# A change to a kernel

A Trainium2 kernel in raw Bass. Each change is traced through the code before it is run; then its result is given, and at the end why.

## The inputs

The reference program's inputs, by name, type and shape:

~~~text
x: float32 [64, 128, 256]
ctx_1024: float32 [64, 128, 256]
g_xattn: float32 [2]
g_ffn: float32 [2]
L0_ffn_w1: float32 [1024, 256]
L0_ffn_conv_w: float32 [1024, 1, 3]
L0_ffn_conv_b: float32 [1024]
L0_ffn_w2: float32 [256, 1024]
L1_xattn_Wq: float32 [256, 256]
L1_xattn_Wk: float32 [256, 256]
L1_xattn_Wv: float32 [256, 256]
L1_ffn_gate_weight: float32 [8, 256]
L1_ffn_e_score_correction_bias: float32 [8]
L1_ffn_gate_proj: float32 [8, 128, 256]
L1_ffn_up_proj: float32 [8, 128, 256]
L1_ffn_down_proj: float32 [8, 256, 128]
~~~

## The kernel

This version passes the check below. Parts that the changes do not touch are left out, as marked.

~~~python
from contextlib import ExitStack
import concourse.bass as bass
from concourse import mybir
F32 = mybir.dt.float32
F16 = mybir.dt.float16
ALU = mybir.AluOpType
ACT = mybir.ActivationFunctionType
AX = mybir.AxisListType
P = 128
TILES = 64
D = 256
DC = D // P
HEADS = 16
DH = D // HEADS
SLOT = 4 * DH
VW = 2 * DH
HG = 4
NG = HEADS // HG
PAIRS = HEADS // 2
UNROLL = 8
HID = 1024
HC = HID // P
GT = 4
# ... lines 24 to 28 left out
WS = 32.0
XS = 64.0
LN_EPS = 1e-5
MAGIC = 12582912.0
def reach(engine, semaphore, value):
    if isinstance(value, int) and value <= 0:
        return
    engine.wait_ge(semaphore, value)
# ... lines 37 to 41 left out
            step(j * period + u, u)
    for i in range(count, count + tail):
        step(i, i % period)
def head_of(g, k):
    return 8 * (g // 2) + 2 * k + g % 2, g % 2
def inside(t, count):
# ... lines 48 to 78 stand in the diff
            pool.wait_ge(const_made, 1)
            nc.gpsimd.affine_select(out=m.ident32[:, :], in_=m.ident32[:, :], pattern=[[-1, P]], compare_op=ALU.is_equal,
                                    fill=0.0, base=0, channel_multiplier=1).then_inc(const_made, 1)
            pool.wait_ge(const_made, 2)
# ... lines 83 to 100 stand in the diff
            def _(sp):
# ... lines 102 to 126 stand in the diff
        hi = ctx.enter_context(nc.sbuf_tensor("proj_hi", [P, 3, DC, D], F16))
        lo = ctx.enter_context(nc.sbuf_tensor("proj_lo", [P, 3, DC, D], F16))
        loaded, hi_ok, lo_ok, turned, copied = (sem(f"proj_{n}") for n in ("loaded", "hi_ok", "lo_ok", "turned", "copied"))
        def start_loads(sp):
            for n, name in enumerate(("L1_xattn_Wq", "L1_xattn_Wk", "L1_xattn_Wv")):
                sp.dma_start(raw[:, n, :, :], io[name].rearrange("(c p) d -> p c d", p=P)).then_inc(loaded, 16)
        deviation_stage(nc, m, sem, "deviation", start_loads)
        block = ctx.enter_context(nc.Block())
        @block.vector
        def _(dve):
            dve.wait_ge(loaded, 48)
            dve.wait_ge(hi_ok, 1)
            nc.vector.scalar_tensor_tensor(out=lo[:], in0=raw[:], scalar=WS, in1=hi[:], op0=ALU.mult, op1=ALU.subtract).then_inc(lo_ok, 1)
            for n in range(4):
                dve.wait_ge(turned, n + 1)
                dst = (w_hi, w_lo)[n // 2][:, n % 2, :]
                nc.vector.tensor_copy(dst, psum[n % 2][:, 0:6 * P]).then_inc(copied, 1)
            dve.wait_ge(copied, 4)
        @block.scalar
        def _(act):
            act.wait_ge(loaded, 48)
            nc.scalar.activation(hi[:], raw[:], ACT.Copy, scale=WS).then_inc(hi_ok, 1)
        @block.gpsimd
        def _(pool):
            make_spread(pool)
        @block.tensor
        def _(pe):
            for n in range(4):
                pe.wait_ge((hi_ok, lo_ok)[n // 2], 1)
                reach(pe, copied, n - 1)
                src = (hi, lo)[n // 2]
                for k in range(6):
                    last = nc.tensor.transpose(psum[n % 2][:, k * P:(k + 1) * P],
                                               src[:, k // 2, k % 2, (n % 2) * P:(n % 2 + 1) * P], m.ident16[:, :])
                last.then_inc(turned, 1)
# ... lines 162 to 165 left out
        def _(sp):
            sp.nop()
def attention_stage(nc, io, m, layer, sem_scope):
    L = layer
    scale = WS if layer else 1.0
    TL, SL, EL, VL = (n + L for n in (1, 2, 3, 4))
    FL, last_lag = VL + 1, VL + 2
    head = UNROLL * (-(-last_lag // UNROLL))
    with ExitStack() as ctx:
        held = []
        ctx.callback(recycle, nc, held)
        def sem(name):
            held.append(nc.alloc_semaphore(f"a{layer}_{name}"))
            return held[-1]
        def sb(name, shape, dt):
            return ctx.enter_context(nc.sbuf_tensor(f"a{layer}_{name}", shape, dt))
        def bank(name, dt=F32):
            return ctx.enter_context(nc.psum_tensor(f"a{layer}_{name}", [P, 2048 // (4 if dt == F32 else 2)], dt))
        def banks(name):
            return ctx.enter_context(nc.psum_tensor(f"a{layer}_{name}", [P, 2 * HG * P], F32))
        if layer:
            turn = q_bank = k_bank = bank("turn", F16)
        else:
            q_bank, k_bank = bank("turn0", F16), bank("turn1", F16)
# ... lines 190 to 192 left out
        def make_spread(pool):
            nc.gpsimd.memset(spread[:], scale * scale).then_inc(spread_made, 1)
            pool.wait_ge(spread_made, 1)
            nc.gpsimd.affine_select(out=spread[:], in_=spread[:], pattern=[[-1, PAIRS], [0, P]],
                                    compare_op=ALU.is_equal, fill=0.0, base=0, channel_multiplier=1).then_inc(spread_made, 1)
            pool.wait_ge(spread_made, 2)
            nc.gpsimd.affine_select(out=spread[:], in_=spread[:], pattern=[[-1, PAIRS], [0, P]],
                                    compare_op=ALU.not_equal, fill=scale * scale, base=-SLOT, channel_multiplier=1).then_inc(spread_made, 1)
            pool.wait_ge(spread_made, 3)
        if layer:
# ... lines 203 to 210 stand in the diff
        else:
            out_t = bank("out_t")
        KR, VR = 2, (4 if layer else UNROLL)
        q_stack = sb("q_stack", [P, 2, HEADS, 4, DH], F16)
        k_stack = sb("k_stack", [P, KR, HEADS, 4, DH], F16)
        q_turned = sb("q_turned", [P, 4, HEADS // 2, P], F16)
        k_turned = sb("k_turned", [P, 4, HEADS // 2, P], F16)
        normed = sb("normed", [P, 2, D], F32)
        v_pad = sb("v_pad", [P, VR, HEADS, VW], F32)
        exp32 = sb("exp32", [P, 2, NG, HG * P], F32)
        out_t_sb = sb("out_t_sb", [P, NG, P], F32)
        maxes = sb("maxes", [P, HEADS], F32)
        neg_max = sb("neg_max", [P, 2, 2, SLOT], F16)
        neg_max_t = sb("neg_max_t", [P, 2, P], F16)
        rsum = sb("rsum", [P, HEADS], F32)
# ... lines 226 to 231 stand in the diff
        q_turn, k_turn, m_turn = sem("q_turn"), sem("k_turn"), sem("m_turn")
        q_copied, k_copied, m_copied = sem("q_copied"), sem("k_copied"), sem("m_copied")
        scores_ok, max_ok, neg_ok = sem("scores_ok"), sem("max_ok"), sem("neg_ok")
        scores_t_ok, exp_ok, v_ok = sem("scores_t_ok"), sem("exp_ok"), sem("v_ok")
        values_ok, evicted, out_ok, rsum_ok, out_read, fin_ok = (sem(n) for n in (
            "values_ok", "evicted", "out_ok", "rsum_ok", "out_read", "fin_ok"))
# ... lines 238 to 259 stand in the diff
                def _(sp):
                    sp.wait_ge(cl_ok, 3 * EXPERTS)
                    load_experts(nc, sp, io, m)
            heads = lambda ap: ap.rearrange("p (h d) -> p h d", h=HEADS)
            twice = lambda ap: ap.rearrange("p (h a d) -> p h a d", h=HEADS, a=1).broadcast_to([P, HEADS, 2, DH])
            block_of = lambda g: 2 * (g % 2) + g // 2
# ... lines 266 to 268 left out
            def _(pe):
# ... lines 270 to 273 left out
                def do_scores(t, u, p):
                    if p == 0:
                        reach(pe, q_copied, t + 1)
                        reach(pe, k_copied, t + 1)
                    reach(pe, max_ok, t * 2 + p)
                    for k in range(HG):
                        for half in range(2):
                            h, _ = head_of(2 * p + half, k)
                            r = SLOT * half
                            last = nc.tensor.matmul(score[:, column(half, k)], q_turned[r:r + SLOT, u % 4, h // 2, :],
                                                    k_turned[r:r + SLOT, u % 4, h // 2, :], start=True, stop=True)
                    last.then_inc(scores_ok, 1)
                def do_scores_t(t, u, p):
# ... lines 287 to 301 left out
                def do_values(t, u):
# ... lines 303 to 313 left out
                    last.then_inc(values_ok, 1)
                def turn_out(t):
                    reach(pe, evicted, t + 1)
                    if not layer:
                        reach(pe, out_read, t)
                    for n in range(NG):
                        last = nc.tensor.transpose(out[:, n * P:(n + 1) * P], out_t_sb[:, n, :], m.ident32[:, :])
                    last.then_inc(out_ok, 1)
                def turn_stack(dst, stack, signal):
                    for n in range(PAIRS):
# ... lines 324 to 329 stand in the diff
                        reach(pe, nl_ok, t + 1)
                        reach(pe, cl_ok, t + 1)
                        reach(pe, k_copied, t - 1)
                        for n in range(4 * DC):
                            last = nc.tensor.transpose(turn[:, n * P:(n + 1) * P],
                                                       split[:, u % 2, n // DC, (n % DC) * P:(n % DC + 1) * P], m.ident16[:, :])
                        last.then_inc(s_turn, 1)
                    def project(dst, first, cols, u, source, signal):
                        for n, (part, w) in enumerate(parts):
                            for c in range(DC):
                                last = nc.tensor.matmul(dst[:, 0:cols], split_t[:, u % 2, (part + source) * DC + c, :],
                                                        w[:, c, first:first + cols], start=(n == 0 and c == 0), stop=(n == 2 and c == DC - 1))
                        last.then_inc(signal, 1)
                def step(i, u):
# ... lines 344 to 361 stand in the diff
                            reach(pe, s_copied, i)
                        elif not layer:
                            reach(pe, q_copied, i - TL)
# ... lines 365 to 392 stand in the diff
            @block.vector
            def _(dve):
                def take_max(t, p):
# ... lines 396 to 401 stand in the diff
                    uT, uS, uE, uF = ((u - lag) % UNROLL for lag in (TL, SL, EL, FL))
                    if run_exps:
                        reach(dve, m_turn, i - (EL - 1))
                        nc.vector.tensor_copy(neg_max_t[:, uE % 2, :], neg_turned).then_inc(m_copied, 1)
                    if run_project:
                        reach(dve, s_turn, i)
                        reach(dve, kv_proj, i - 2)
                        nc.vector.tensor_copy(split_t[:, (u - 1) % 2, :, :], turn[:, :].rearrange("p (n k) -> p n k", k=P)).then_inc(s_copied, 1)
                    if run_scores:
                        reach(dve, neg_ok, i - SL)
                        take_max(i - SL, 0)
                    if run_turn:
                        reach(dve, q_turn, i - (TL - 1))
                        nc.vector.tensor_copy(q_turned[:, uT % 4, :, :], q_bank[:, :].rearrange("p (n k) -> p n k", k=P)).then_inc(q_copied, 1)
                    if layer and inside(i - 2, TILES):
# ... lines 417 to 457 stand in the diff
                        nc.vector.bn_stats(m.stats[:, t, :], m.x[:, t, :])
                run_steps(dve, step, UNROLL, head, TILES, last_lag)
            @block.scalar
            def _(act):
                nc.scalar.preload_act_table(ACT.Exp)
                def do_exp(t, u, p):
                    reach(act, scores_t_ok, t * 2 + (p + 1))
                    if p == 0:
                        reach(act, values_ok, t - 1)
                    nc.scalar.activation(exp32[:, u % 2, 2 * p:2 * p + 2, :], score_t[:, :].rearrange("p (g n) -> p g n", g=2), ACT.Exp,
                                         scale=DH ** -0.5 / (scale * scale)).then_inc(exp_ok, 1)
# ... lines 469 to 481 stand in the diff
                            reach(act, k_turn, i - 1)
                            nc.scalar.activation(k_stack[:, u % KR, :, 0:3:2, :], twice(m.ctx[:, i, :]), ACT.Copy).then_inc(kh_ok, 1)
                    if layer and inside(i - 1, TILES):
# ... lines 485 to 502 stand in the diff
                        nc.scalar.activation(k_stack[:, (u - 1) % 2, :, 0:3:2, :], twice(kv_ps[:, 0:D]), ACT.Relu).then_inc(kh_ok, 1)
                    if inside(i - VL, TILES):
                        t = i - VL
# ... lines 506 to 511 stand in the diff
                def step(i, u):
                    if inside(i, TILES):
                        if layer:
                            reach(pool, ch_ok, i + 1)
                            nc.gpsimd.tensor_tensor(split[:, u % 2, 3, :], m.ctx[:, i, :], split[:, u % 2, 1, :],
                                                    ALU.subtract).then_inc(cl_ok, 1)
                        else:
                            reach(pool, kh_ok, i + 1)
                            nc.gpsimd.tensor_tensor(k_stack[:, u % KR, :, 1, :], heads(m.ctx[:, i, :]), k_stack[:, u % KR, :, 0, :],
                                                    ALU.subtract).then_inc(kl_ok, 1)
                            nc.gpsimd.tensor_tensor(v_pad[:, u % VR, :, 0:DH], heads(m.ctx[:, i, :]),
                                                    gate[:, 0:1, None].broadcast_to([P, HEADS, DH]), ALU.mult).then_inc(v_ok, 1)
                            reach(pool, qh_ok, i + 1)
# ... lines 525 to 530 stand in the diff
                    if inside(i - FL, TILES):
                        t = i - FL
                        reach(pool, out_read, t + 1)
                        nc.gpsimd.tensor_tensor(m.x[:, t, :], m.x[:, t, :], mixed[:, (u - FL) % 2, :], ALU.add).then_inc(fin_ok, 1)
                run_steps(pool, step, UNROLL, head, TILES, last_lag)
def bitnet_stage(nc, io, m):
    lag, head = 3, 4
    with ExitStack() as ctx:
        def sem(name):
            return ctx.enter_context(nc.semaphore(f"b_{name}"))
        def sb(name, shape, dt=F32):
            return ctx.enter_context(nc.sbuf_tensor(f"b_{name}", shape, dt))
        def bank(name, dt=F32):
            return ctx.enter_context(nc.psum_tensor(f"b_{name}", [P, 2048 // (4 if dt == F32 else 2)], dt))
# ... lines 545 to 555 left out
        with ExitStack() as prep:
            raw = [prep.enter_context(nc.sbuf_tensor(f"b_raw{n}", [P, 2048], F32)) for n in range(2)]
# ... lines 558 to 563 left out
            def start_loads(sp):
                sp.dma_start(raw[0][:].rearrange("p (c d) -> p c d", c=HC), io["L0_ffn_w1"].rearrange("(c p) d -> p c d", p=P)).then_inc(w1_in, 16)
                sp.dma_start(raw[1][:].rearrange("p (c d) -> p c d", c=DC), io["L0_ffn_w2"].rearrange("(c p) d -> p c d", p=P)).then_inc(w_in, 16)
                with nc.allow_non_contiguous_dma(reason="small"):
                    sp.dma_start(taps[:], io["L0_ffn_conv_w"].rearrange("(c p) a k -> p c (a k)", p=P)).then_inc(taps_in, 16)
                    sp.dma_start(conv_b[:], io["L0_ffn_conv_b"].rearrange("(c p) -> p c", p=P)).then_inc(taps_in, 16)
            deviation_stage(nc, m, sem, "deviation", start_loads)
# ... lines 571 to 614 left out
        normed = sb("normed", [P, GT, D])
# ... lines 616 to 633 left out
        with nc.Block() as block:
# ... lines 635 to 789 left out
            def _(act):
                nc.scalar.preload_act_table(ACT.Silu)
                def split(j):
# ... lines 793 to 795 left out
                def step(j, u):
                    for c in range(HC + 3):
                        if c < HC and inside(j - 1, GROUPS):
# ... lines 799 to 803 left out
                            nc.scalar.activation(hidden[:, (u - 1) % 2, c, :], hid[c % 2][:, :], ACT.Identity, scale=taps[:, c, 1:2],
                                                 bias=conv_b[:, c:c + 1])
# ... lines 806 to 851 left out
def expert_stage(nc, io, m):
    lag, head = 2, 2
    with ExitStack() as ctx:
        def sem(name):
            return ctx.enter_context(nc.semaphore(f"e_{name}"))
        def sb(name, shape, dt=F32):
            return ctx.enter_context(nc.sbuf_tensor(f"e_{name}", shape, dt))
        def bank(name, dt=F32):
            return ctx.enter_context(nc.psum_tensor(f"e_{name}", [P, 2048 // (4 if dt == F32 else 2)], dt))
# ... lines 861 to 863 left out
        wt = {name: sb(f"{name}_t", [P, 2, DC, EXPERTS * P], F16) for name in ("gate", "up")}
        down_t = sb("down_t", [P, 2, EXPERTS, D], F16)
        router = sb("router", [P, 2, DC, EXPERTS], F16)
        bias = m.router_bias
# ... lines 868 to 871 left out
        with ExitStack() as prep:
            raw, raw_r, loaded = m.expert_raw, m.router_raw, m.expert_loaded
# ... lines 874 to 900 left out
            def _(act):
                for n in range(4):
                    if n < 3:
                        act.wait_ge(loaded[n], 16 if n < 2 else 32)
                        nc.scalar.activation(hi[n][:], raw[n], ACT.Copy, scale=WS).then_inc(hi_made, 1)
                    for c in range(DC if n else 0):
                        act.wait_ge(hi_turned, 2 * (n - 1) + c + 1)
                        dst, blocks = turned_to(n - 1, 0, c)
                        nc.scalar.activation(dst, blocks(turn[c][:, :]), ACT.Copy).then_inc(hi_copied, 1)
                act.wait_ge(hi_copied, 6)
# ... lines 911 to 931 left out
            def _(pe):
                for n in range(3):
                    for part, (made, turned, copied, dst, src) in enumerate((
                            (hi_made, hi_turned, hi_copied, turn, hi), (lo_made, lo_turned, lo_copied, turn_lo, lo))):
                        pe.wait_ge(made, n + 1)
                        for c in range(DC):
                            reach(pe, copied, 2 * n + c - 1)
                            for e in range(EXPERTS):
                                last = nc.tensor.transpose(dst[c][:, e * P:(e + 1) * P], src[n][:, e, c * P:(c + 1) * P], m.ident16[:, :])
                            last.then_inc(turned, 1)
        normed = sb("normed", [P, GT, D])
# ... lines 943 to 963 left out
        with nc.Block() as block:
            @block.sync
            def _(sp):
                view = io["out"].rearrange("b s d -> s b d")
                def step(j, u):
                    if inside(j - 2, GROUPS):
                        t = j - 2
                        reach(sp, fin_ok, t + 1)
                        sp.dma_start(view[:, (t * GT):(t * GT) + GT, :] if isinstance(t, int) else view[:, bass.ds(t * GT, GT), :],
                                     m.x[:, (t * GT):(t * GT) + GT, :] if isinstance(t, int) else m.x[:, bass.ds(t * GT, GT), :]).then_inc(stored, 16)
                run_steps(sp, step, 2, head, GROUPS, lag)
                sp.wait_ge(stored, 16 * GROUPS)
# ... lines 976 to 1049 left out
            def _(dve):
# ... lines 1051 to 1064 left out
                def route(j, piece):
# ... lines 1066 to 1070 left out
                    def ranks(values, count, above, equal, before, rank):
                        theirs = values[:, :, None, :].broadcast_to([P, GT, count, count])
                        own = values[:, :, :, None].broadcast_to([P, GT, count, count])
                        first = before[:, None, :, :].broadcast_to([P, GT, count, count])
# ... lines 1075 to 1132 left out
            def _(act):
                nc.scalar.preload_act_table(ACT.Sigmoid)
                def step(j, u):
# ... lines 1136 to 1139 left out
                    for e in range(EXPERTS):
# ... lines 1141 to 1145 left out
                        if inside(j - 1, GROUPS):
                            reach(act, act3_ok, n + 1)
                            reach(act, down_ok, n - 1)
                            nc.scalar.activation(a_parts[:, e % 2, 0, :], act3[:, e % 2, :], ACT.Copy).then_inc(ahi_ok, 1)
# ... lines 1150 to 1155 left out
            def _(pool):
                def step(j, u):
                    if inside(j, GROUPS):
                        reach(pool, hi_ok, j + 1)
                        nc.gpsimd.tensor_tensor(n_parts[:, 1, :, :], normed[:], n_parts[:, 0, :, :], ALU.subtract).then_inc(lo_ok, 1)
                    for e in range(EXPERTS):
                        if inside(j - 1, GROUPS):
                            reach(pool, ahi_ok, (j - 1) * EXPERTS + (e + 1))
                            nc.gpsimd.tensor_tensor(a_parts[:, e % 2, 1, :], act3[:, e % 2, :], a_parts[:, e % 2, 0, :],
                                                    ALU.subtract).then_inc(alo_ok, 1)
                run_steps(pool, step, 2, head, GROUPS, lag)
def build_program(nc, io):
    with ExitStack() as ctx:
        m = Shared()
        def sb(name, shape, dt=F32):
            return ctx.enter_context(nc.sbuf_tensor(name, shape, dt))
        def sem(name):
            return ctx.enter_context(nc.semaphore(name))
        m.x = sb("x", [P, TILES, D])
        m.gates, m.tanh_gates = sb("gates", [P, 4]), sb("tanh_gates", [P, 4])
        m.ident32, m.ident16 = sb("ident32", [P, P]), sb("ident16", [P, P], F16)
        m.ones32 = sb("ones32", [P, P])
        m.stats = sb("stats", [P, TILES, 6])
        m.mean2 = sb("mean", [P, TILES])
        m.root = sb("root", [P, TILES])
        m.rstd2 = sb("rstd", [P, TILES])
        m.rstd, m.mean = m.rstd2[:, :], m.mean2[:, :]
        m.router_raw, m.router_bias = sb("router_raw", [P, DC, EXPERTS]), sb("router_bias", [P, EXPERTS])
# ... lines 1184 to 1190 stand in the diff
        m.rstd, m.mean = m.rstd2[:, :], m.mean2[:, :]
        attention_stage(nc, io, m, 1, sem)
        deviation_stage(nc, m, sem, "dev3")
        m.rstd, m.mean = (v[:, :].rearrange("p (j k) -> p j k", k=GT) for v in (m.rstd2, m.mean2))
        expert_stage(nc, io, m)
_INS = ["x", "ctx_1024", "g_xattn", "g_ffn", "L0_ffn_w1", "L0_ffn_conv_w", "L0_ffn_conv_b", "L0_ffn_w2",
        "L1_xattn_Wq", "L1_xattn_Wk", "L1_xattn_Wv", "L1_ffn_gate_weight", "L1_ffn_e_score_correction_bias",
        "L1_ffn_gate_proj", "L1_ffn_up_proj", "L1_ffn_down_proj"]
def kernel(**inputs):
# ... lines 1200 to 1204 left out
    arrays, io = {}, {}
    for name in _INS:
        a = np.ascontiguousarray(inputs[name])
        arrays[f"in_{name}"] = a
        io[name] = nc.dram_tensor(f"in_{name}", a.shape, mb.dt.from_np(a.dtype), kind="ExternalInput").ap()
    io["out"] = nc.dram_tensor("out", (TILES, P, D), mb.dt.float32, kind="ExternalOutput").ap()
# ... lines 1211 to 1213 left out
~~~

## The check

Each version is built for the chip and then run in the instruction-level simulator with its race detector on. The run must end, and the outputs must be finite and agree with the reference within bounds. A version can fail by a data race, a semaphore race, a deadlock, NaN or inf, wrong values, a read of memory that it has not written, or a refusal by the build. The simulator fills memory that was never written with NaN and refuses most reads of bytes that still belong to an earlier tile. The race detector takes semaphore waits and drains, with what follows from them, as order. Queue order serves between TensorE's matmuls and transposes, except in the row-tile case below; on another engine it does not order a compute instruction's write after an earlier compute instruction's read, whatever the distance. It also counts as data races, when nothing orders them, two engines on one PSUM bank and 32-partition quadrant, reads included; two matmuls from different row tiles of one tiling mode into one bank and quadrant; and two Pool instructions in which different Q7 cores both read or both write the same 16 partitions, the cores being counted from each operand's start partition. A wait on an engine's compute instruction covers its earlier compute instructions. Most reads of SBUF or PSUM bytes last written under another tensor's name are refused, padding included.

## Change 1, to the kernel above

~~~diff
--- before.py
+++ after.py
@@ -48,31 +48,39 @@
     return not isinstance(t, int) or 0 <= t < count
 class Shared:
     pass
-def load_stage(nc, io, m, sem):
-    chunks = 4
-    per = TILES // chunks
-    x_in = [sem(f"x_loaded{c}") for c in range(chunks)]
-    ctx_in = m.ctx_in = [sem(f"ctx_loaded{c}") for c in range(chunks)]
-    gates_in = sem("gates_loaded")
-    const_made = sem("constants_made")
-    tanh_made = sem("tanh_made")
+X_CUTS = (0, 16, 32, 48, 60, TILES)
+CTX_CUTS = (0, UNROLL, 32, TILES)
+def start_stage(nc, io, m, sem, fill_constants, make_spread):
+    x_in = [sem(f"x_loaded{c}") for c in range(len(X_CUTS) - 1)]
+    m.ctx_in = [sem(f"ctx_loaded{c}") for c in range(len(CTX_CUTS) - 1)]
+    gates_in, tanh_made, const_made = sem("gates_loaded"), sem("tanh_made"), sem("constants_made")
+    counted = sem("x_counted")
+    steps = deviation_signals(sem, "first")
     x_view = io["x"].rearrange("b s d -> s b d")
     ctx_view = io["ctx_1024"].rearrange("b s d -> s b d")
     with nc.Block() as block:
         @block.sync
         def _(sp):
-            for c in range(chunks):
-                sp.dma_start(m.x[:, c * per:(c + 1) * per, :], x_view[:, c * per:(c + 1) * per, :]).then_inc(x_in[c], 16)
-            for c in range(chunks):
-                sp.dma_start(m.ctx[:, c * per:(c + 1) * per, :], ctx_view[:, c * per:(c + 1) * per, :]).then_inc(ctx_in[c], 16)
-            sp.wait_ge(ctx_in[0], 16)
+            def load_x(c):
+                a, b = X_CUTS[c:c + 2]
+                sp.dma_start(m.x[:, a:b, :], x_view[:, a:b, :]).then_inc(x_in[c], 16)
+            def load_ctx(c):
+                a, b = CTX_CUTS[c:c + 2]
+                sp.dma_start(m.ctx[:, a:b, :], ctx_view[:, a:b, :]).then_inc(m.ctx_in[c], 16)
+            for c in range(len(x_in) - 1):
+                load_x(c)
+            load_ctx(0)
+            load_x(len(x_in) - 1)
+            for c in range(1, len(m.ctx_in)):
+                load_ctx(c)
         @block.scalar
         def _(act):
             act.dma_start(m.gates[:, 0:2], io["g_xattn"].rearrange("(a n) -> a n", a=1).broadcast_to([P, 2])).then_inc(gates_in, 16)
             act.dma_start(m.gates[:, 2:4], io["g_ffn"].rearrange("(a n) -> a n", a=1).broadcast_to([P, 2])).then_inc(gates_in, 16)
             act.wait_ge(gates_in, 32)
             nc.scalar.activation(m.tanh_gates[:, :], m.gates[:, :], ACT.Tanh).then_inc(tanh_made, 1)
-            act.wait_ge(tanh_made, 1)
+            nc.scalar.preload_act_table(ACT.Sqrt)
+            deviation_root(nc, act, m, steps)
         @block.gpsimd
         def _(pool):
             nc.gpsimd.memset(m.ident32[:, :], 1.0).then_inc(const_made, 1)
@@ -83,18 +91,42 @@
             nc.gpsimd.tensor_copy(m.ident16[:, :], m.ident32[:, :]).then_inc(const_made, 1)
             nc.gpsimd.memset(m.ones32[:, :], 1.0).then_inc(const_made, 1)
             pool.wait_ge(const_made, 4)
+            make_spread(pool)
         @block.vector
         def _(dve):
-            for c in range(chunks):
+            fill_constants(dve, tanh_made)
+            for c in range(len(x_in)):
                 dve.wait_ge(x_in[c], 16)
-                with dve.Fori(c * per // UNROLL, (c + 1) * per // UNROLL) as j:
-                    for u in range(UNROLL):
-                        nc.vector.bn_stats(m.stats[:, j * UNROLL + u, :], m.x[:, j * UNROLL + u, :])
+                for t in range(X_CUTS[c], X_CUTS[c + 1]):
+                    last = nc.vector.bn_stats(m.stats[:, t, :], m.x[:, t, :])
+            last.then_inc(counted, 1)
+            dve.wait_ge(counted, 1)
+            deviation_chain(nc, dve, m, steps)
+def deviation_signals(sem, name):
+    steps = Shared()
+    steps.joined, steps.biased, steps.rooted, steps.inverted = (sem(f"{name}_{n}") for n in ("joined", "biased", "rooted", "inverted"))
+    return steps
+def deviation_chain(nc, dve, m, steps):
+    even_mean, even_dev, odd_mean, odd_dev = (m.stats[:, :, k] for k in (1, 2, 4, 5))
+    nc.vector.tensor_tensor(m.mean2[:, :], even_mean, odd_mean, ALU.add).then_inc(steps.joined, 1)
+    nc.vector.tensor_tensor(m.root[:, :], even_mean, odd_mean, ALU.subtract).then_inc(steps.joined, 1)
+    nc.vector.tensor_tensor(m.rstd2[:, :], even_dev, odd_dev, ALU.add).then_inc(steps.joined, 1)
+    dve.wait_ge(steps.joined, 3)
+    nc.vector.tensor_scalar(m.mean2[:, :], m.mean2[:, :], 0.5, None, ALU.mult).then_inc(steps.joined, 1)
+    nc.vector.scalar_tensor_tensor(out=m.root[:, :], in0=m.root[:, :], scalar=D / 4.0, in1=m.root[:, :],
+                                   op0=ALU.mult, op1=ALU.mult).then_inc(steps.joined, 1)
+    dve.wait_ge(steps.joined, 5)
+    nc.vector.tensor_tensor(m.rstd2[:, :], m.rstd2[:, :], m.root[:, :], ALU.add).then_inc(steps.joined, 1)
+    dve.wait_ge(steps.joined, 6)
+    nc.vector.tensor_scalar(m.rstd2[:, :], m.rstd2[:, :], 1.0 / D, LN_EPS, ALU.mult, ALU.add).then_inc(steps.biased, 1)
+    dve.wait_ge(steps.rooted, 1)
+    nc.vector.reciprocal(m.rstd2[:, :], m.root[:, :]).then_inc(steps.inverted, 1)
+    dve.wait_ge(steps.inverted, 1)
+def deviation_root(nc, act, m, steps):
+    act.wait_ge(steps.biased, 1)
+    nc.scalar.activation(m.root[:, :], m.rstd2[:, :], ACT.Sqrt).then_inc(steps.rooted, 1)
 def deviation_stage(nc, m, sem, name, start_loads=None):
-    joined = sem(f"{name}_joined")
-    biased = sem(f"{name}_biased")
-    rooted = sem(f"{name}_rooted")
-    inverted = sem(f"{name}_inverted")
+    steps = deviation_signals(sem, name)
     with nc.Block() as block:
         if start_loads is not None:
             @block.sync
@@ -102,25 +134,10 @@
                 start_loads(sp)
         @block.vector
         def _(dve):
-            even_mean, even_dev, odd_mean, odd_dev = (m.stats[:, :, k] for k in (1, 2, 4, 5))
-            nc.vector.tensor_tensor(m.mean2[:, :], even_mean, odd_mean, ALU.add).then_inc(joined, 1)
-            nc.vector.tensor_tensor(m.root[:, :], even_mean, odd_mean, ALU.subtract).then_inc(joined, 1)
-            nc.vector.tensor_tensor(m.rstd2[:, :], even_dev, odd_dev, ALU.add).then_inc(joined, 1)
-            dve.wait_ge(joined, 3)
-            nc.vector.tensor_scalar(m.mean2[:, :], m.mean2[:, :], 0.5, None, ALU.mult).then_inc(joined, 1)
-            nc.vector.scalar_tensor_tensor(out=m.root[:, :], in0=m.root[:, :], scalar=D / 4.0, in1=m.root[:, :],
-                                           op0=ALU.mult, op1=ALU.mult).then_inc(joined, 1)
-            dve.wait_ge(joined, 5)
-            nc.vector.tensor_tensor(m.rstd2[:, :], m.rstd2[:, :], m.root[:, :], ALU.add).then_inc(joined, 1)
-            dve.wait_ge(joined, 6)
-            nc.vector.tensor_scalar(m.rstd2[:, :], m.rstd2[:, :], 1.0 / D, LN_EPS, ALU.mult, ALU.add).then_inc(biased, 1)
-            dve.wait_ge(rooted, 1)
-            nc.vector.reciprocal(m.rstd2[:, :], m.root[:, :]).then_inc(inverted, 1)
-            dve.wait_ge(inverted, 1)
+            deviation_chain(nc, dve, m, steps)
         @block.scalar
         def _(act):
-            act.wait_ge(biased, 1)
-            nc.scalar.activation(m.root[:, :], m.rstd2[:, :], ACT.Sqrt).then_inc(rooted, 1)
+            deviation_root(nc, act, m, steps)
 def projection_weights(nc, io, m, w_hi, w_lo, psum, make_spread, sem):
     with ExitStack() as ctx:
         raw = ctx.enter_context(nc.sbuf_tensor("proj_raw", [P, 3, DC, D], F32))
@@ -203,8 +220,6 @@
             w_hi, w_lo = sb("w_hi", [P, DC, 3 * D], F16), sb("w_lo", [P, DC, 3 * D], F16)
             halves = [score[:, n * HG * P:(n + 1) * HG * P].bitcast(F16) for n in range(2)]
             projection_weights(nc, io, m, w_hi, w_lo, halves, make_spread, sem)
-        else:
-            deviation_stage(nc, m, sem, "deviation")
         out = bank("out")
         if layer:
             q_ps, kv_ps, out_t = bank("q_ps"), bank("kv_ps"), out
@@ -226,6 +241,8 @@
         mixed = sb("mixed", [P, 2, D], F32)
         gate = sb("gate", [P, 1], F32)
         if layer:
+            sign, shift = sb("sign", [P, 1], F32), sb("shift", [P, TILES], F32)
+        if layer:
             split = sb("split", [P, 2, 4, D], F16)
             split_t = sb("split_t", [P, 2, 4 * DC, P], F16)
         made, nf_ok, qh_ok, ql_ok, kh_ok, kl_ok = (sem(n) for n in ("made", "nf_ok", "qh_ok", "ql_ok", "kh_ok", "kl_ok"))
@@ -238,22 +255,34 @@
         if layer:
             nh_ok, nl_ok, ch_ok, cl_ok = sem("nh_ok"), sem("nl_ok"), sem("ch_ok"), sem("cl_ok")
             s_turn, s_copied, q_proj, kv_proj = sem("s_turn"), sem("s_copied"), sem("q_proj"), sem("kv_proj")
-        with nc.Block() as block:
-            @block.vector
-            def _(dve):
-                nc.vector.memset(q_stack[:, :, :, 3, :], 0.0).then_inc(made, 1)
-                nc.vector.memset(neg_max[:], 0.0).then_inc(made, 1)
-                nc.vector.memset(k_stack[:, :, :, 3, :], 0.0).then_inc(made, 1)
-                nc.vector.memset(v_pad[:], 0.0).then_inc(made, 1)
-                dve.wait_ge(made, 4)
-                nc.vector.memset(k_stack[:, :, :, 3, 0:1], 1.0).then_inc(made, 1)
-                nc.vector.memset(v_pad[:, :, :, DH:DH + 1], 1.0).then_inc(made, 1)
-                nc.vector.tensor_scalar(gate[:], m.tanh_gates[:, layer:layer + 1], 1.0 / scale, None, ALU.mult).then_inc(made, 1)
-                dve.wait_ge(made, 7)
-            if not layer:
-                @block.gpsimd
-                def _(pool):
-                    make_spread(pool)
+        def fill_constants(dve, tanh_made=None):
+            nc.vector.memset(q_stack[:, :, :, 3, :], 0.0).then_inc(made, 1)
+            nc.vector.memset(neg_max[:], 0.0).then_inc(made, 1)
+            nc.vector.memset(k_stack[:, :, :, 3, :], 0.0).then_inc(made, 1)
+            nc.vector.memset(v_pad[:], 0.0).then_inc(made, 1)
+            dve.wait_ge(made, 4)
+            nc.vector.memset(k_stack[:, :, :, 3, 0:1], 1.0).then_inc(made, 1)
+            nc.vector.memset(v_pad[:, :, :, DH:DH + 1], 1.0).then_inc(made, 1)
+            if tanh_made is not None:
+                dve.wait_ge(tanh_made, 1)
+            nc.vector.tensor_scalar(gate[:], m.tanh_gates[:, layer:layer + 1], 1.0 / scale, None, ALU.mult).then_inc(made, 1)
+            dve.wait_ge(made, 7)
+            if layer:
+                nc.vector.scalar_tensor_tensor(out=shift[:], in0=m.mean, scalar=-1.0, in1=m.rstd, op0=ALU.mult, op1=ALU.mult).then_inc(made, 1)
+                nc.vector.tensor_scalar(sign[:], gate[:], 0.0, 2.0, ALU.is_ge, ALU.mult).then_inc(made, 1)
+                dve.wait_ge(made, 9)
+                nc.vector.tensor_scalar(sign[:], sign[:], 1.0, None, ALU.subtract).then_inc(made, 1)
+                dve.wait_ge(made, 10)
+                nc.vector.tensor_tensor(gate[:], gate[:], sign[:], ALU.mult).then_inc(made, 1)
+                nc.vector.tensor_scalar(v_pad[:, :, :, DH:DH + 1], v_pad[:, :, :, DH:DH + 1], sign[:, 0:1], None, ALU.mult).then_inc(made, 1)
+                dve.wait_ge(made, 12)
+        if layer:
+            with nc.Block() as block:
+                @block.vector
+                def _(dve):
+                    fill_constants(dve)
+        else:
+            start_stage(nc, io, m, sem_scope, fill_constants, make_spread)
         with nc.Block() as block:
             if layer:
                 @block.sync
@@ -324,6 +353,13 @@
                         last = nc.tensor.transpose(dst[:, n * P:(n + 1) * P], stack[:, 2 * n:2 * n + 2, :, :].rearrange("p h a d -> p (h a d)"),
                                                    m.ident16[:, :])
                     last.then_inc(signal, 1)
+                def turn_k(t, u):
+                    reach(pe, kl_ok, t + 1)
+                    if layer:
+                        reach(pe, q_copied, t + 1)
+                    else:
+                        reach(pe, k_copied, t)
+                    turn_stack(k_bank, k_stack[:, u % KR, :, :, :], k_turn)
                 if layer:
                     parts = ((0, w_hi), (0, w_lo), (2, w_hi))
                     def turn_split(t, u):
@@ -344,18 +380,20 @@
                     run_turn, run_scores, run_exps, run_values, run_out = (inside(i - lag, TILES) for lag in (TL, SL, EL, VL, FL))
                     run_project = layer and inside(i - 1, TILES)
                     uT, uS, uE, uV = ((u - lag) % UNROLL for lag in (TL, SL, EL, VL))
+                    if run_scores:
+                        do_scores(i - SL, uS, 0)
                     if run_exps:
                         if layer and inside(i - 2, TILES):
                             reach(pe, ql_ok, i - 1)
                         turn_maxima(i - EL, uE)
                     if run_project:
                         turn_split(i - 1, (u - 1) % UNROLL)
-                    if run_scores:
-                        do_scores(i - SL, uS, 0)
+                    if run_exps:
+                        do_scores_t(i - EL, uE, 0)
                     if layer and run_out:
                         turn_out(i - FL)
-                    if run_exps:
-                        do_scores_t(i - EL, uE, 0)
+                    if run_turn and not layer:
+                        turn_k(i - TL, uT)
                     if run_turn:
                         reach(pe, ql_ok, i - (TL - 1))
                         if run_project:
@@ -365,28 +403,24 @@
                             if run_exps:
                                 reach(pe, m_copied, i - (EL - 1))
                         turn_stack(q_bank, q_stack[:, uT % 2, :, :, :], q_turn)
-                    if run_scores:
-                        do_scores(i - SL, uS, 1)
-                    if not layer and run_out:
-                        turn_out(i - FL)
                     if run_project:
                         reach(pe, s_copied, i)
                         reach(pe, ql_ok, i - 1)
                         if run_exps:
                             reach(pe, m_copied, i - (EL - 1))
                         project(q_ps, 0, D, (u - 1) % UNROLL, 0, q_proj)
-                    if run_turn:
-                        reach(pe, kl_ok, i - (TL - 1))
-                        if layer:
-                            reach(pe, q_copied, i - (TL - 1))
-                        else:
-                            reach(pe, k_copied, i - TL)
-                        turn_stack(k_bank, k_stack[:, uT % KR, :, :, :], k_turn)
+                    if run_scores:
+                        do_scores(i - SL, uS, 1)
+                    if run_exps:
+                        do_scores_t(i - EL, uE, 1)
+                    if run_turn and layer:
+                        turn_k(i - TL, uT)
+                    if not layer and run_out:
+                        turn_out(i - FL)
                     if run_project:
                         reach(pe, v_ok, i - 1)
+                        reach(pe, kl_ok, i - 1)
                         project(kv_ps, D, 2 * D, (u - 1) % UNROLL, 1, kv_proj)
-                    if run_exps:
-                        do_scores_t(i - EL, uE, 1)
                     if run_values:
                         do_values(i - VL, uV)
                 run_steps(pe, step, UNROLL, head, TILES, last_lag)
@@ -396,6 +430,16 @@
                     reach(dve, scores_ok, t * 2 + (p + 1))
                     nc.vector.tensor_reduce(maxes[:, p * PAIRS:(p + 1) * PAIRS], score[:, :].rearrange("p (h k) -> p h k", k=P),
                                             AX.X, ALU.max).then_inc(max_ok, 1)
+                def divide(t, u):
+                    reach(dve, out_ok, t + 1)
+                    sums = out[:, :].rearrange("p (n d) -> p n d", d=VW)
+                    nc.vector.reciprocal(rsum[:, :], sums[:, :, DH]).then_inc(rsum_ok, 1)
+                    reach(dve, rsum_ok, t + 1)
+                    reach(dve, fin_ok, t - 1)
+                    nc.vector.tensor_tensor(mixed[:, u % 2, :].rearrange("p (n r d) -> p r n d", r=2, d=DH),
+                                            out[:, :].rearrange("p (r n d) -> p r n d", r=2, d=VW)[:, :, :, 0:DH],
+                                            rsum[:, :].rearrange("p (r n) -> p r n", r=2)[:, :, :, None].broadcast_to([P, 2, PAIRS, DH]),
+                                            ALU.mult).then_inc(out_read, 1)
                 def step(i, u):
                     run_front, run_project = inside(i, TILES), layer and inside(i - 1, TILES)
                     run_turn, run_scores, run_exps, run_fin = (inside(i - lag, TILES) for lag in (TL, SL, EL, FL))
@@ -417,41 +461,25 @@
                         reach(dve, kh_ok, i - 1)
                         nc.vector.scalar_tensor_tensor(out=k_stack[:, (u - 2) % 2, :, 1, :], in0=heads(kv_ps[:, 0:D]), scalar=0.0,
                                                        in1=k_stack[:, (u - 2) % 2, :, 0, :], op0=ALU.max, op1=ALU.subtract).then_inc(kl_ok, 1)
-                        reach(dve, values_ok, i - 5)
-                        nc.vector.tensor_scalar(v_pad[:, (u - 2) % VR, :, 0:DH], heads(kv_ps[:, D:2 * D]), 0.0, gate[:, 0:1],
-                                                ALU.max, ALU.mult).then_inc(v_ok, 1)
-                    if run_fin:
-                        t = i - FL
-                        reach(dve, out_ok, t + 1)
-                        sums = out[:, :].rearrange("p (n d) -> p n d", d=VW)
-                        nc.vector.reciprocal(rsum[:, :], sums[:, :, DH]).then_inc(rsum_ok, 1)
-                    if run_front:
-                        if layer:
-                            reach(dve, nh_ok, i - 1)
-                            reach(dve, nl_ok, i - 1)
-                        else:
-                            reach(dve, qh_ok, i - 1)
-                            reach(dve, ql_ok, i - 1)
+                    if not layer and run_front:
+                        reach(dve, qh_ok, i - 1)
+                        reach(dve, ql_ok, i - 1)
                         nc.vector.tensor_scalar(normed[:, u % 2, :], m.x[:, i, :], m.mean[:, bass.ds(i, 1)], m.rstd[:, bass.ds(i, 1)],
                                                 ALU.subtract, ALU.mult).then_inc(nf_ok, 1)
-                    if run_fin:
-                        reach(dve, rsum_ok, t + 1)
-                        reach(dve, fin_ok, t - 1)
-                        nc.vector.tensor_tensor(mixed[:, uF % 2, :].rearrange("p (n r d) -> p r n d", r=2, d=DH),
-                                                out[:, :].rearrange("p (r n d) -> p r n d", r=2, d=VW)[:, :, :, 0:DH],
-                                                rsum[:, :].rearrange("p (r n) -> p r n", r=2)[:, :, :, None].broadcast_to([P, 2, PAIRS, DH]),
-                                                ALU.mult).then_inc(out_read, 1)
+                    if layer and run_fin:
+                        divide(i - FL, uF)
                     if run_scores:
                         take_max(i - SL, 1)
+                        reach(dve, max_ok, (i - SL) * 2 + 2)
+                        nc.vector.tensor_scalar(neg_max[:, uS % 2, :, 0:PAIRS].rearrange("p r (a k) -> p r a k", k=HG),
+                                                maxes[:, :].rearrange("p (a r k) -> p r a k", r=2, k=HG), -1.0 / (scale * scale), None,
+                                                ALU.mult).then_inc(neg_ok, 1)
                     if run_project:
                         reach(dve, qh_ok, i)
                         nc.vector.scalar_tensor_tensor(out=q_stack[:, (u - 1) % 2, :, 2, :], in0=heads(q_ps[:, 0:D]), scalar=0.0,
                                                        in1=q_stack[:, (u - 1) % 2, :, 0, :], op0=ALU.max, op1=ALU.subtract).then_inc(ql_ok, 1)
-                    if run_scores:
-                        reach(dve, max_ok, (i - SL) * 2 + 2)
-                        nc.vector.tensor_scalar(neg_max[:, uS % 2, :, 0:PAIRS].rearrange("p r (a k) -> p r a k", k=HG),
-                                                maxes[:, :].rearrange("p (a r k) -> p r a k", r=2, k=HG), -1.0 / (scale * scale), None,
-                                                ALU.mult).then_inc(neg_ok, 1)
+                    if not layer and run_fin:
+                        divide(i - FL, uF)
                     if inside(i - last_lag, TILES):
                         t = i - last_lag
                         reach(dve, fin_ok, t + 1)
@@ -469,13 +497,16 @@
                 def step(i, u):
                     run_exps = inside(i - EL, TILES)
                     uE = (u - EL) % UNROLL
-                    if not layer and isinstance(i, int) and i == head - 1:
-                        for loaded in m.ctx_in[1:]:
+                    if not layer and isinstance(i, int) and i in (0, head - 1):
+                        for loaded in m.ctx_in[1:] if i else m.ctx_in[:1]:
                             act.wait_ge(loaded, 16)
                     if run_exps:
                         do_exp(i - EL, uE, 0)
                     if inside(i, TILES):
                         if layer:
+                            reach(act, nl_ok, i - 1)
+                            nc.scalar.activation(normed[:, u % 2, :], m.x[:, i, :], ACT.Identity, scale=m.rstd[:, bass.ds(i, 1)],
+                                                 bias=shift[:, bass.ds(i, 1)]).then_inc(nf_ok, 1)
                             reach(act, s_turn, i - 1)
                             nc.scalar.activation(split[:, u % 2, 1, :], m.ctx[:, i, :], ACT.Copy).then_inc(ch_ok, 1)
                         else:
@@ -485,18 +516,17 @@
                         reach(act, q_proj, i)
                         reach(act, q_turn, i - 2)
                         nc.scalar.activation(q_stack[:, (u - 1) % 2, :, 0:2, :], twice(q_ps[:, 0:D]), ACT.Relu).then_inc(qh_ok, 1)
-                    if layer and inside(i, TILES):
-                        reach(act, nf_ok, i + 1)
-                        nc.scalar.activation(split[:, u % 2, 0, :], normed[:, u % 2, :], ACT.Copy).then_inc(nh_ok, 1)
-                    if run_exps:
+                    if run_exps and layer:
+                        do_exp(i - EL, uE, 1)
+                    if inside(i - TL, TILES):
+                        reach(act, k_turn, i - (TL - 1))
+                        nc.scalar.activation(k_turned[:, (u - TL) % 4, :, :], k_bank[:, :].rearrange("p (n k) -> p n k", k=P), ACT.Copy).then_inc(k_copied, 1)
+                    if run_exps and not layer:
                         do_exp(i - EL, uE, 1)
                     if not layer and inside(i, TILES):
                         reach(act, nf_ok, i + 1)
                         reach(act, q_turn, i - 1)
                         nc.scalar.activation(q_stack[:, u % 2, :, 0:2, :], twice(normed[:, u % 2, :]), ACT.Copy).then_inc(qh_ok, 1)
-                    if inside(i - TL, TILES):
-                        reach(act, k_turn, i - (TL - 1))
-                        nc.scalar.activation(k_turned[:, (u - TL) % 4, :, :], k_bank[:, :].rearrange("p (n k) -> p n k", k=P), ACT.Copy).then_inc(k_copied, 1)
                     if layer and inside(i - 1, TILES):
                         reach(act, kv_proj, i)
                         reach(act, k_turn, i - 2)
@@ -506,6 +536,9 @@
                         reach(act, values_ok, t + 1)
                         reach(act, out_ok, t)
                         nc.scalar.activation(out_t_sb[:].rearrange("p n k -> p (n k)"), out_t[:, :], ACT.Copy).then_inc(evicted, 1)
+                    if layer and inside(i - 1, TILES):
+                        nc.scalar.activation(v_pad[:, (u - 1) % VR, :, 0:DH], heads(kv_ps[:, D:2 * D]), ACT.Relu,
+                                             scale=gate[:, 0:1]).then_inc(v_ok, 1)
                 run_steps(act, step, UNROLL, head, TILES, last_lag)
             @block.gpsimd
             def _(pool):
@@ -525,6 +558,8 @@
                             nc.gpsimd.tensor_tensor(q_stack[:, u % 2, :, 2, :], heads(normed[:, u % 2, :]), q_stack[:, u % 2, :, 0, :],
                                                     ALU.subtract).then_inc(ql_ok, 1)
                     if layer and inside(i, TILES):
+                        reach(pool, nf_ok, i + 1)
+                        nc.gpsimd.tensor_copy(split[:, u % 2, 0, :], normed[:, u % 2, :]).then_inc(nh_ok, 1)
                         reach(pool, nh_ok, i + 1)
                         nc.gpsimd.tensor_tensor(split[:, u % 2, 2, :], normed[:, u % 2, :], split[:, u % 2, 0, :],
                                                 ALU.subtract).then_inc(nl_ok, 1)
@@ -1184,7 +1219,6 @@
         m.ctx = sb("ctx", [P, TILES, D])
         m.expert_raw = [m.ctx[:, n * EXPERTS:(n + 1) * EXPERTS, :] for n in range(3)]
         m.expert_loaded = [sem(f"expert_loaded{n}") for n in range(4)]
-        load_stage(nc, io, m, sem)
         attention_stage(nc, io, m, 0, sem)
         m.rstd, m.mean = (v[:, :].rearrange("p (j k) -> p j k", k=GT) for v in (m.rstd2, m.mean2))
         bitnet_stage(nc, io, m)
~~~

### Trace

1. The hunks, in order.
 - `load_stage` becomes `start_stage`: `x_in` (5), `m.ctx_in` (3), `counted`, `steps`; `m.x`, `m.ctx`, `m.stats`, `m.root`, `m.rstd2`. SP's wait on `ctx_in[0]` goes.
 - The deviation code is split into `deviation_chain` and `deviation_root`.
 - Layer 0's `deviation_stage` call is removed.
 - New `sign` [P,1] and `shift` [P,64].
 - `fill_constants` replaces a block; `made` goes to 12 in layer 1.
 - PE: `turn_k` is split out, `do_scores`, `do_scores_t` and `turn_out` are reordered, and `project(kv_ps…)` gains a `kl_ok` wait.
 - DVE: `divide` is factored out; layer 1's `normed` and `v_pad` writes leave DVE.
 - ACT: waits on `ctx_in` at i = 0 and at `head - 1`; gains layer 1's `normed` (Identity) and `v_pad` (Relu from `kv_ps`); exp and k copy are reordered.
 - Pool: gains the `split[:, u % 2, 0, :]` copy. `load_stage` leaves `build_program`.

2. Start stage. Does anything read `m.ctx` before its DMA lands? ACT waits `m.ctx_in[:1]` at i = 0, covering tiles 0..7 (`CTX_CUTS` 0, 8). Layer 0 has VL = 4 and `last_lag` = 6, so head = 8; at i = 7 ACT waits for the rest, before tile 8. Pool reads `m.ctx` only after `kh_ok`, which ACT raises after those waits. Closed. `bn_stats` waits for each `x_in[c]`; `counted` sits on the last one and covers the earlier ones, so the chain reads complete statistics. `gate` reads `m.tanh_gates` after `dve.wait_ge(tanh_made, 1)`. ACT's write to `m.root` follows `biased`, which follows `joined` 6. No cycle: ACT needs gates only, then DVE.

3. Layer 1 constants. `made` reaches 7, then `shift` and `sign` make 9, the subtraction 10, `gate` and `v_pad` 12, each awaited before its reader. `sign` is +1 or -1, `gate` becomes its absolute value, and the ones column carries the sign. Then Relu(|g|·v) divided by sign·sum equals g·relu(v)/sum. Algebra holds. `shift` is -mean·rstd, right for Identity with scale rstd. The new space is 260 bytes per partition.

4. Layer 0 loop (lags 1, 2, 3, 4, 5), step i. PE order: scores(i-2,0), maxima(i-3), scores_t(i-3,0), k turn(i-1), q turn(i-1), scores(i-2,1), scores_t(i-3,1), turn_out(i-5), values(i-4).
 Can it deadlock? Scores p0 need `q_copied`, `k_copied` ≥ i-1 and `max_ok` ≥ 2(i-2), all from step i-1. The q turn needs `m_copied` ≥ i-2, DVE's first act of step i. Scores p1 need `take_max(i-2,0)`, which precedes DVE's wait for `q_turn`. ACT's k copy waits `k_turn` ≥ i, issued before anything on PE that needs `do_exp(i-3,1)`. `divide(i-5)` needs `turn_out(i-5)`, whose `evicted` ≥ i-4 comes from ACT step i-1. No cycle appears in the printed waits.

5. Layer 0 reuse. `k_turned` slot (i-1)%4 last held tile i-5, read through PE step i-2; ACT's wait on `k_turn` ≥ i covers that. `rsum` is rewritten after `out_ok`, and `turn_out` waited on `out_read`, so the previous `tensor_tensor` is done. `mixed` has `fin_ok` ≥ t-1. These close.

6. Layer 1 (lags 2, 3, 4, 5, 6): `v_pad`, VR = 4. ACT step i writes tile i-1, whose slot held tile i-5. Just before, ACT executes `reach(act, values_ok, t + 1)` with t = i-5. That closes the reuse. `normed` on ACT waits `nl_ok` ≥ i-1, so tile i-2 has been read by Pool's copy and subtraction.

7. The `turn` bank in layer 1: `turn_split(i-1)` waits `k_copied` ≥ i-2; the q turn waits `s_copied` ≥ i; `turn_k` waits `q_copied` ≥ i-1. At i = 65, with no projection, scores(62,0) has already waited `k_copied` ≥ 63. Closed.

8. The `kv_ps` bank: `kv_ps` is one bank of 512 fp32 words. Writer: `project(kv_ps, D, 2 * D, …)`, waiting `v_ok` and `kl_ok` ≥ i-1, which covers both readers of the previous tile. But the readers are now on two engines:
 - ACT, step i: `twice(kv_ps[:, 0:D])` raising `kh_ok`, then the eviction, then `heads(kv_ps[:, D:2 * D])` raising `v_ok`, both reads for tile i-1.
 - DVE, step i+1: `reach(dve, kh_ok, i - 1)` (its own i), then `in0=heads(kv_ps[:, 0:D])` raising `kl_ok`, for tile i-1.
 Question: what orders ACT's second read against DVE's read? `kh_ok` belongs to the earlier ACT instruction and says nothing of the later one. The ACT read has no wait on `kl_ok`.

9. Indirect order, tile 0. ACT step 1: normed(1), ch(1), qh(0), kh(0) making `kh_ok` 1, then v(0) (no eviction yet). DVE step 2 before kl(0): `s_turn` ≥ 2 needs PE's `turn_split(1)`, hence `nl_ok` and `cl_ok` 2, which need Pool work on tile 1 from ACT's normed(1) and ch(1), both ahead of kh(0). `q_turn` ≥ 1 needs `ql_ok` ≥ 1, from qh(0), also ahead. `kh_ok` ≥ 1 is kh(0) itself. None reaches v(0). So kl(0) and v(0) may run together on one bank and all four quadrants.

10. A middle trip, DVE step 21 and tile 19. Before kl(19) come `m_turn` ≥ 18, `s_turn` ≥ 21, `scores_ok` ≥ 37 and `q_turn` ≥ 20. PE's q turn(19) follows `turn_out(15)`, which waits `evicted` ≥ 16: ACT step 20's eviction of tile 15. That is the instruction just before v(19), so it still does not cover v(19). The printed waits on `v_ok` before this point do not help: the PE's wait for `project` of tile 20 comes later in PE step 21, and `kv_proj` ≥ 19 concerns tile 18. The values code is left out, but values in step 20 use tile 15 and need no v(19).

11. The Trainium skill's PSUM page says that ScalarE and VectorE on one bank and quadrant collide even when both read, disjoint columns included. Before the change both the `v_pad` and `kl` reads were on DVE, and `kh` was ordered before them by `kh_ok`; moving one to ACT opens the pair. The detector counts reads of one bank and quadrant by two engines.

12. Remaining places: layer 1's `q_ps` reads are ordered by `qh_ok` before `ql`, and `maxima` by `ql_ok` ≥ i-1. Layer 1's order on PE shows no cycle, since `kl_ok` ≥ i-1 needs DVE's step i only up to `kl`, whose `q_turn` is issued earlier. No new operand is plainly illegal.

13. Weighing: start stage and layer 0 appear sound, and the values come out right in algebra. The unordered ACT and DVE reads of `kv_ps` in layer 1 exist from tile 0 on, on every schedule, as a missing order. The forecast is a data race, a PSUM bank conflict.

Verdict before the run: it fails with a data race (chance of passing: 7 in 100).

### Result

The version failed with a data race.

~~~text
PsumBankConflict: PSUM bank conflict (core 0): DVE READ(a1_kv_ps) and the earlier Activation READ(a1_kv_ps) both use PSUM bank 7, partitions 0-31, and nothing orders them: the earlier instruction is Activation instruction #846 and engine DVE is only synchronized with Activation instructions through #845.
Prior Instruction I-8428 : ACT Activation out=[dt.float32@a1_v_pad_set:[[2048, 128], [32, 16], [1, 16]]] in=[dt.float32@a1_kv_ps_set+256:[[512, 128], [1, 256]], 0, dt.float32@a1_gate_set:[[1, 128], [1, 1]], 0] func=ActivationFunctionType.Relu  update:S[a1_v_ok]++1
Current Instruction I-7850 : DVE TensorScalarPtr wait:S[a1_kh_ok]>=1 out=[dt.float16@a1_k_stack_set+16:[[2048, 128], [64, 16], [1, 16]]] in=[dt.float32@a1_kv_ps_set:[[512, 128], [1, 256]], 0, dt.float16@a1_k_stack_set:[[2048, 128], [64, 16], [1, 16]]] op0=AluOpType.max reverse0=False op1=AluOpType.subtract reverse1=False apply_transpose=False is_tensor_scalar_addr=False is_scalar_tensor_tensor=True is_tensor_tensor_scan=False negate_second_output=False  update:S[a1_kl_ok]++1
~~~

## Trying a fix

Steps 8 to 10 found this fault: Activation instruction #846 is the `v_pad` Relu (I-8428), #845 the `kh_ok` Relu that DVE's wait reaches, and I-7850 is `kl`, on bank 7. `kl` must wait for `v_ok`; making ACT wait instead would tie its eviction order to DVE.

~~~diff
--- before.py
+++ after.py
@@ -460,4 +460,5 @@
                     if layer and inside(i - 2, TILES):
                         reach(dve, kh_ok, i - 1)
+                        reach(dve, v_ok, i - 1)
                         nc.vector.scalar_tensor_tensor(out=k_stack[:, (u - 2) % 2, :, 1, :], in0=heads(kv_ps[:, 0:D]), scalar=0.0,
                                                        in1=k_stack[:, (u - 2) % 2, :, 0, :], op0=ALU.max, op1=ALU.subtract).then_inc(kl_ok, 1)
~~~

At DVE step i, `kl` handles tile i-2, whose `v_ok` count is i-1, so the Relu read precedes it. The new risk is a deadlock: that Relu ends ACT step i-1 behind `values_ok` for tile i-6, the last PE work of step i-1. The printed waits there need DVE only through step i-1, so no cycle appears. The left-out values code and a race hidden later in layer 1 remain the doubts. Chance of passing: 83 in 100.

The patched version passed the check.

The passing run bears out that `kl` lacked an order after the Relu; the patched version was not run on a chip. The added wait cures the fault; through it DVE also waits behind the eviction and the `values_ok` wait that stand before the Relu on ACT. The `kh_ok` wait above it becomes redundant. A wait on ACT before the Relu would hold the next step's eviction behind DVE, but not the eviction of its own step, which stands before the Relu. No hunk was tested alone.

## Why change 1 failed

The rule comes from the message and from the Trainium skill's PSUM page: ScalarE and VectorE on one bank and quadrant at once collide, reads included. In the kernel before the change both reads stood on DVE, and ACT's `kh` read was ordered by `kh_ok`. On the chip the result can be wrong when the reads overlap: the page measured such reads raising `PSUM_COLLISION` and returning wrong data.

The trace in hindsight. Steps 8, 9 and 11 decided it, and they hold. Step 8's PE waits, `v_ok` and `kl_ok`, order only the next bank write and not the two reads. Step 10 rested partly on left-out code: "values in step 20 use tile 15 and need no v(19)" concerns `do_values`, whose body is mostly not printed; tile 0, in step 9, is enough for the finding. The passing run of the patched version settles the doubts over the start stage, layer 0's order and the constants for the simulator only.

To carry over. When one of two reads of a PSUM bank moves to another engine, check that a wait, or a chain of waits, orders the two reads one way or the other wherever they share a 32-partition quadrant. A wait that reaches only an earlier instruction of the other engine is not enough, and disjoint columns of one bank and quadrant still collide.
